# A change to a kernel

A Trainium2 kernel in Tile for eight cores. Each change is traced through the code before it is run; then its result is given, and at the end why.

## The reference

~~~python
import numpy as np
import jax
import jax.numpy as jnp
def _softmax(x, axis=-1):
    return jax.nn.softmax(x, axis=axis)
def _gelu(x):
    return jax.nn.gelu(x, approximate=True)
def _silu(x):
    return jax.nn.silu(x)
def _sigmoid(x):
    return jax.nn.sigmoid(x)
def _layernorm(x, axis=-1, eps=1e-05):
    m = jnp.mean(x, axis=axis, keepdims=True)
    v = jnp.var(x, axis=axis, keepdims=True)
    return (x - m) / jnp.sqrt(v + eps)
def _scatter_add(tgt, idx, src, axis=0):
    return tgt.at[idx].add(src)
def _segment_sum(src, seg, n):
    return jax.ops.segment_sum(src, seg, n)
kernel_name = 'mk_seq_preln_d1_jaxref_r8_c0f5d7'
def setup_float32(seed: int=0):
    np.random.seed(seed)
    _w = jnp.asarray
    def _L0_attn_setup():
        import jax, jax.numpy as jnp
        import numpy as np
        EPS = 1e-08
        def log_g(x):
            return jnp.where(x >= 0, jnp.log(jax.nn.relu(x) + 0.5 + EPS), -jax.nn.softplus(-x) + EPS)
        key = jax.random.key(0)
        k_x, k_w = jax.random.split(key)
        B, S, D, H = (8, 512, 128, 128)
        x_t = jax.random.normal(k_x, (B, S, D), dtype=jnp.float32)
        std = np.sqrt(2.0 / (5.0 * (3 * H)))
        W = jax.random.normal(k_w, (3 * H, D), dtype=jnp.float32) * std
        return {'x_t': x_t, 'W': W}
    _L0_attn_in = _L0_attn_setup()
    def _L0_ffn_setup():
        import jax, jax.numpy as jnp
        import numpy as np
        B, S, D, E, F = (2, 256, 128, 8, 512)
        key = jax.random.key(0)
        k1, k2, k3, k4 = jax.random.split(key, 4)
        x = jax.random.normal(k1, (B, S, D), dtype=jnp.float32)
        gate_w = jax.random.normal(k2, (E, D), dtype=jnp.float32) * 0.02
        w1 = jax.random.normal(k3, (E, D, F), dtype=jnp.float32) * 0.02
        w2 = jax.random.normal(k4, (E, F, D), dtype=jnp.float32) * 0.02
        return {'x': x, 'gate_w': gate_w, 'w1': w1, 'w2': w2}
    _L0_ffn_in = _L0_ffn_setup()
    _d = {'L0_attn_x_t': _L0_attn_in['x_t'], 'L0_attn_W': _L0_attn_in['W'], 'L0_ffn_gate_w': _L0_ffn_in['gate_w'], 'L0_ffn_w1': _L0_ffn_in['w1'], 'L0_ffn_w2': _L0_ffn_in['w2']}
    _x0 = _d['L0_attn_x_t']
    _d['L0_attn_x_t'] = jax.random.normal(jax.random.fold_in(jax.random.key(0), 1), (16, 256, 128), dtype=_x0.dtype)
    del _x0
    return _d
def reference_float32(L0_attn_x_t, L0_attn_W, L0_ffn_gate_w, L0_ffn_w1, L0_ffn_w2):
    def _L0_attn_ref(x_t, W):
        import jax, jax.numpy as jnp
        import numpy as np
        EPS = 1e-08
        def log_g(x):
            return jnp.where(x >= 0, jnp.log(jax.nn.relu(x) + 0.5 + EPS), -jax.nn.softplus(-x) + EPS)
        H = W.shape[0] // 3
        gates = jnp.einsum('bsd,hd->bsh', x_t, W)
        f_gate = gates[..., :H]
        i_gate = gates[..., H:2 * H]
        hidden = gates[..., 2 * H:]
        diff = jax.nn.softplus(-f_gate) - jax.nn.softplus(-i_gate)
        log_f = -jax.nn.softplus(diff)
        log_i = -jax.nn.softplus(-diff)
        log_tilde_h = log_g(hidden)
        log_values = log_i + log_tilde_h
        log_coeffs = log_f
        a_star = jnp.cumsum(log_coeffs + EPS, axis=1)
        log_h0_plus_b_star = jax.lax.cumlogsumexp(log_values - a_star, axis=1)
        h_t = jnp.exp(a_star + log_h0_plus_b_star)
        return h_t
    def _L0_ffn_ref(x, gate_w, w1, w2):
        import jax, jax.numpy as jnp
        import numpy as np
        B, S, D, E, F = (2, 256, 128, 8, 512)
        b, s, d = x.shape
        n_experts = w1.shape[0]
        tokens = x.reshape(-1, d)
        logits = tokens @ gate_w.T
        expert_ids = jnp.argmax(logits, axis=-1)
        dispatch = jax.nn.one_hot(expert_ids, n_experts, dtype=tokens.dtype)
        h = jnp.einsum('td,edf->etf', tokens, w1)
        h = jax.nn.gelu(h, approximate=False)
        out_e = jnp.einsum('etf,efd->etd', h, w2)
        out = jnp.einsum('etd,te->td', out_e, dispatch)
        return out.reshape(b, s, d)
    x = L0_attn_x_t
    x = x + _L0_attn_ref(_layernorm(x, axis=-1), L0_attn_W)
    x = x + _L0_ffn_ref(_layernorm(x, axis=-1), L0_ffn_gate_w, L0_ffn_w1, L0_ffn_w2)
    return x
_drawn_inputs = setup_float32
def setup_float32(seed=0):
    import zlib
    import numpy as np
    out = dict(_drawn_inputs(seed))
    spreads = {}
    factors = {}
    for name, (base, spread) in spreads.items():
        noise = np.random.default_rng([zlib.crc32(name.encode()), seed]).standard_normal(out[name].shape)
        drawn = base * np.exp(spread * noise) if base else spread * noise
        out[name] = jnp.asarray(drawn.astype(out[name].dtype))
    for name, factor in factors.items():
        out[name] = (out[name] * factor).astype(out[name].dtype)
    return out
def setup_inputs():
    return {k: jnp.asarray(v).astype(jnp.bfloat16) for k, v in setup_float32(0).items()}
def reference(**inputs):
    out = reference_float32(**{k: v.astype(jnp.float32) for k, v in inputs.items()})
    return jax.tree.map(lambda v: v.astype(jnp.bfloat16), out)
~~~

## The kernel

This version passes the check below.

~~~python
import concourse.bass as bass
from concourse import mybir
from concourse.libnrt import PhysicalAddress
from concourse.replica_groups import get_dma_mask_from_physical, logical_to_physical_core_id
AF = mybir.ActivationFunctionType
OP = mybir.AluOpType
AX = mybir.AxisListType
BF = mybir.dt.bfloat16
F16 = mybir.dt.float16
F32 = mybir.dt.float32
U32 = mybir.dt.uint32
I32 = mybir.dt.int32
ET = mybir.EngineType
B, S, D, E, F = 16, 256, 128, 8, 512
T = 4
C = 64
NS = E * C
NX = D + E + 1
LN_EPS = 1e-05
EPS = 1e-08
def mask_to_root(arm, r):
    base = arm.logical - arm.logical % 8
    node = arm.node_id_4
    return get_dma_mask_from_physical(logical_to_physical_core_id(base + r, node), logical_to_physical_core_id(base, node))
def input_shard_spec():
    return {"L0_attn_x_t": (("core_a", "core_b", "hbm"), None, None)}
def kernel(tc, ins, outs):
    nc = tc.nc
    out = outs[0]
    x_in = ins["L0_attn_x_t"]
    w_in = ins["L0_attn_W"]
    gw_in = ins["L0_ffn_gate_w"]
    w1_in = ins["L0_ffn_w1"]
    w2_in = ins["L0_ffn_w2"]
    with (
        tc.sbuf_pool(name="const", bufs=1) as cp,
        tc.sbuf_pool(name="work", bufs=8) as wp,
        tc.tile_pool(name="psa", bufs=3, space=bass.MemoryType.PSUM) as psa,
        tc.tile_pool(name="psb", bufs=2, space=bass.MemoryType.PSUM) as psb,
        tc.tile_pool(name="psr", bufs=1, space=bass.MemoryType.PSUM) as psr,
        tc.tile_pool(name="psx", bufs=2, space=bass.MemoryType.PSUM) as psx,
    ):
        x = cp.tile([128, 2, 2, D], BF, name="x")
        gw = cp.tile([E, D], BF, name="gw")
        xv = x_in[:, :, :].rearrange("b (p j) d -> b p j d", j=2)
        nc.sync.dma_start(out=x[:, 0], in_=xv[0])
        nc.scalar.dma_start(out=x[:, 1], in_=xv[1])
        wT = cp.tile([128, 3, 128], BF, name="wT")
        nc.sync.dma_start_transpose(out=wT[:].rearrange("d c p -> d (c p)"), in_=w_in[:, :])
        nc.sync.dma_start(out=gw[:], in_=gw_in[:, :])
        w1 = cp.tile([128, E, F], BF, name="w1")
        w2 = cp.tile([128, E, 4, D], BF, name="w2")
        for e in range(0, E, 4):
            nc.sync.dma_start(out=w1[:, e : e + 4], in_=w1_in[e : e + 4, :, :].rearrange("e d f -> d e f"))
            nc.sync.dma_start(out=w2[:, e : e + 4], in_=w2_in[e : e + 4, :, :].rearrange("e (p c) d -> p e c d", c=4))
        eps = cp.tile([128, 1], F32, name="eps")
        mhalf = cp.tile([128, 2], F32, name="mhalf")
        onesb = cp.tile([128, 128], BF, name="onesb")
        many = cp.tile([128, 128], BF, name="many")
        ident = cp.tile([128, 128], BF, name="ident")
        identh = cp.tile([128, 128], F16, name="identh")
        aug = cp.tile([128, 2, NX], F32, name="aug")
        tri = cp.tile([128, 128], BF, name="tri")
        iota8 = cp.tile([128, 2, E], F32, name="iota8")
        base = cp.tile([1, 2, E], BF, name="base")
        iotas = cp.tile([128, NS], F16, name="iotas")
        iotap = cp.tile([128, 4], F32, name="iotap")
        every = [cp.tile([128, 8, 2, D], BF, name=f"every{b}") for b in range(2)]
        nc.vector.memset(onesb[:], 1.0)
        nc.vector.memset(eps[:], LN_EPS)
        nc.vector.memset(many[:], 128.0)
        nc.vector.memset(mhalf[:], -0.5)
        for i in range(2):
            nc.vector.memset(aug[:, i, D + E : NX], (-1.0 if i == 0 else 1.0) / D)
        nc.gpsimd.affine_select(out=ident[:], in_=onesb[:], compare_op=OP.is_equal, fill=0.0, base=0,
                                pattern=[[-1, 128]], channel_multiplier=1)
        nc.gpsimd.affine_select(out=tri[:], in_=onesb[:], compare_op=OP.is_gt, fill=0.0, base=0,
                                pattern=[[1, 128]], channel_multiplier=-1)
        nc.gpsimd.iota(iota8[:], pattern=[[0, 2], [1, E]], base=0, channel_multiplier=0, allow_small_or_imprecise_dtypes=True)
        nc.gpsimd.iota(base[:], pattern=[[0, 2], [C, E]], base=0, channel_multiplier=0, allow_small_or_imprecise_dtypes=True)
        nc.gpsimd.iota(iotas[:], pattern=[[1, NS]], base=0, channel_multiplier=0, allow_small_or_imprecise_dtypes=True)
        nc.gpsimd.iota(iotap[:], pattern=[[2 * C, 4]], base=0, channel_multiplier=1, allow_small_or_imprecise_dtypes=True)
        for b in range(2):
            nc.gpsimd.memset(every[b][:].bitcast(F32), 0.0)
        nc.gpsimd.tensor_copy(aug[:, 0, 0:D], ident[:])
        nc.gpsimd.tensor_copy(identh[:], ident[:])
        st = cp.tile([128, 4, 6], F32, name="st")
        mv = cp.tile([128, 4, 2], F32, name="mv")
        sd = cp.tile([128, 4], F32, name="sd")
        rs = cp.tile([128, 4], F32, name="rs")
        xn = cp.tile([128, 4, D], BF, name="xn")
        xnT = [cp.tile([128, S], BF, name=f"xnT{b}") for b in range(2)]
        sp = [cp.tile([128, 2, S], F32, name=f"sp{b}") for b in range(2)]
        dd = [cp.tile([128, S], F32, name=f"d{b}") for b in range(2)]
        gsum = cp.tile([E, 1], F32, name="gsum")
        gm = cp.tile([E, 1], F32, name="gm")
        gwc = cp.tile([E, D], F32, name="gwc")
        xr = cp.tile([128, 4, 128], F32, name="xr")
        fg = [cp.tile([128, S], F32, name=f"fg{b}") for b in range(2)]
        sh = [cp.tile([128, S], F32, name=f"sh{b}") for b in range(2)]
        gg = [cp.tile([128, S], F32, name=f"gg{b}") for b in range(2)]
        v = [cp.tile([128, S], F32, name=f"v{b}") for b in range(2)]
        hT = [cp.tile([128, S], F32, name=f"hT{b}") for b in range(2)]
        res = [cp.tile([128, 2, D], BF, name=f"res{b}") for b in range(2)]
        m8 = [cp.tile([128, 2, 8], F32, name=f"m8{b}") for b in range(2)]
        i8 = [cp.tile([128, 2, 8], U32, name=f"i8{b}") for b in range(2)]
        mask = [cp.tile([128, 2, E], BF, name=f"mask{b}") for b in range(2)]
        tie = [cp.tile([128, 2], BF, name=f"tie{b}") for b in range(2)]
        prod = [cp.tile([128, 2, E], F32, name=f"prod{b}") for b in range(2)]
        slot = [cp.tile([128, 2], F32, name=f"slot{b}") for b in range(2)]
        slot16 = [cp.tile([128, 2], F16, name=f"slot16{b}") for b in range(2)]
        lg = [cp.tile([128, 2, E + 1], F32, name=f"lg{b}") for b in range(2)]
        sq = cp.tile([128, D], BF, name="sq")
        ss = [cp.tile([128, 2], F32, name=f"ss{b}") for b in range(2)]
        vs = [cp.tile([128, 2], F32, name=f"vs{b}") for b in range(2)]
        rs2 = [cp.tile([128, 2], F32, name=f"rs2{b}") for b in range(2)]
        xc = [cp.tile([128, 2, D], BF, name=f"xc{b}") for b in range(2)]
        P = [cp.tile([128, 2, NS], BF, name=f"P{b}") for b in range(2)]
        xs = [[cp.tile([128, NS // n], BF, name=f"xs{b}{i}") for i in range(n)] for b, n in ((0, 2), (1, 2))]
        srow = [cp.tile([128, S], F16, name=f"srow{b}") for b in range(2)]
        PT = [[cp.tile([128, S], BF, name=f"PT{b}{q}") for q in range(4)] for b in range(2)]
        most = cp.tile([1, 1], I32, name="most")
        warm = cp.tile([128, 1], F32, name="warm")
        def stats(b):
            for j in range(2):
                nc.vector.bn_stats(st[:, 2 * b + j], x[:, b, j])
        def spread(b):
            for j in range(2):
                nc.vector.bn_aggr(mv[:, 2 * b + j], st[:, 2 * b + j])
            bs = slice(2 * b, 2 * b + 2)
            nc.scalar.activation(sd[:, bs], mv[:, bs, 1], AF.Sqrt, bias=eps[:])
        def inverse(b):
            bs = slice(2 * b, 2 * b + 2)
            nc.vector.reciprocal(rs[:, bs], sd[:, bs])
        def normed(b, j, eng, pn):
            t = 2 * b + j
            eng.tensor_scalar(xn[:, t], x[:, b, j], mv[:, t, 0:1], rs[:, t : t + 1], op0=OP.subtract, op1=OP.mult)
            nc.tensor.transpose(pn[:, j], xn[:, t], ident[:])
        def gates(b, pn):
            nc.vector.tensor_copy(xnT[b][:].rearrange("d (p j) -> d j p", j=2), pn[:])
            g = psa.tile([128, 2, S], F32, tag="pa", name="gfi")
            for c in range(2):
                nc.tensor.matmul(g[:, c], lhsT=wT[:, c], rhs=xnT[b][:], start=True, stop=True)
            nc.scalar.activation(sp[b][:], g[:], AF.Softplus, scale=-1.0)
        def drive(b, gh):
            nc.vector.scalar_tensor_tensor(gg[b][:], gh[b][:], 0.5 + EPS, sh[b][:], op0=OP.add, op1=OP.max)
        def weigh(b, eng):
            eng.scalar_tensor_tensor(v[b][:], fg[b][:], 1.0, gg[b][:], op0=OP.subtract, op1=OP.mult)
        def scan(b):
            nc.vector.tensor_tensor_scan(hT[b][:], fg[b][:], v[b][:], 0.0, op0=OP.mult, op1=OP.add)
        def add_state(b):
            for j in range(2):
                hj = hT[b][:].rearrange("d (p j) -> d j p", j=2)[:, j]
                nc.tensor.matmul(x1[b][:, j], lhsT=hj, rhs=aug[:, 1], start=False, stop=j == 1)
        def logits(b):
            nc.vector.tensor_copy(lg[b][:], x1[b][:, :, D:NX])
        def peak(b):
            for j in range(2):
                nc.vector.max(m8[b][:, j], lg[b][:, j, 0:E])
        def squares(b, j):
            nc.scalar.activation(sq[:], x1[b][:, j, 0:D], AF.Square, bias=lg[b][:, j, E : E + 1], accum_out=ss[b][:, j : j + 1])
        def variance(b, js, eng):
            eng.tensor_scalar(vs[b][:, js], ss[b][:, js], 1.0 / D, LN_EPS, op0=OP.mult, op1=OP.add)
        def rstd(b, js):
            nc.gpsimd.tensor_tensor(rs2[b][:, js], vs[b][:, js], mhalf[:, js], op=OP.pow)
        def onehot(b):
            nc.vector.tensor_tensor(mask[b][:], lg[b][:, :, 0:E], m8[b][:, :, 0:1].to_broadcast([128, 2, E]), op=OP.is_equal)
        def ties(b):
            nc.vector.tensor_tensor(tie[b][:], m8[b][:, :, 0], m8[b][:, :, 1], op=OP.is_equal)
        t = {}
        def first(b):
            pool, tag = ((psr, "pr"), (psb, "pb"))[b]
            rk = t["rk", b] = pool.tile([128, 4, E], F32, tag=tag, name="rk")
            nc.tensor.matmul(rk[:, 0:2], lhsT=onesb[0:1, :], rhs=base[:], start=True, stop=False)
        def rank(b):
            rk = t["rk", b]
            nc.tensor.matmul(rk[:, 0:2], lhsT=tri[:], rhs=mask[b][:], start=False, stop=False)
            nc.tensor.matmul(rk[:, 1], lhsT=onesb[:], rhs=mask[b][:, 0], start=False, stop=b == 0)
            if b == 1:
                for i in range(2):
                    for j in range(2):
                        nc.tensor.matmul(rk[:, 2 + i], lhsT=onesb[:], rhs=mask[i][:, j], start=False, stop=False)
                for i in range(2):
                    nc.tensor.matmul(rk[:, 2 + i, 0:2], lhsT=many[:], rhs=tie[i][:], start=False, stop=i == 1)
        def centre(b):
            for j in range(2):
                nc.scalar.activation(xc[b][:, j], x1[b][:, j, 0:D], AF.Identity, bias=lg[b][:, j, E : E + 1])
        def pick(b):
            nc.vector.tensor_tensor(prod[b][:], mask[b][:], t["rk", b][:, 0:2], op=OP.mult)
        def place(b):
            nc.vector.tensor_reduce(slot[b][:], prod[b][:], axis=AX.X, op=OP.add)
        def place16(b):
            nc.vector.tensor_copy(slot16[b][:], slot[b][:])
        def spread_slots(b):
            psl = t["psl", b] = psr.tile([128, 2, 128], F32, tag="pr", name="psl")
            for j in range(2):
                nc.tensor.matmul(psl[:, j], lhsT=slot16[b][:, j : j + 1].to_broadcast([128, 128]), rhs=identh[:], start=True, stop=True)
        def slotrow(b, eng):
            if eng is nc.scalar:
                eng.copy(srow[b][:], t["psl", b][:].rearrange("p t q -> p (t q)"))
            else:
                eng.tensor_copy(srow[b][:], t["psl", b][:].rearrange("p t q -> p (t q)"))
        def sortmat(b, j):
            nc.vector.tensor_scalar(P[b][:, j], iotas[:], slot[b][:, j : j + 1], rs2[b][:, j : j + 1], op0=OP.is_equal, op1=OP.mult)
        def gather(b, j):
            if j == 0:
                if b == 0:
                    t["xs", b] = [psa.tile([128, NS // 2], F32, tag="pa", name="pxs")[:] for _ in range(2)]
                else:
                    pxs = psb.tile([128, NS], F32, tag="pb", name="pxs")
                    t["xs", b] = [pxs[:, i * 256 : (i + 1) * 256] for i in range(2)]
                    t["xs", b, "all"] = pxs
            if b == 0:
                for i in range(2):
                    nc.tensor.matmul(t["xs", b][i], lhsT=xc[b][:, j], rhs=P[b][:, j, i * 256 : (i + 1) * 256], start=j == 0, stop=j == 1)
            else:
                nc.tensor.matmul(t["xs", b, "all"][:], lhsT=xc[b][:, j], rhs=P[b][:, j], start=j == 0, stop=j == 1)
        def sorted_rows(b, i, eng):
            if eng is nc.scalar:
                eng.copy(xs[b][i][:], t["xs", b][i])
            else:
                eng.tensor_copy(xs[b][i][:], t["xs", b][i])
        def unsortmat(b, q):
            nc.vector.tensor_scalar(PT[b][q][:], srow[b][:], iotap[:, q : q + 1], None, op0=OP.is_equal)
        def up(b, q):
            h = t["h", b, q] = psa.tile([128, 2, 4, C], F32, tag="pa", name="h")
            for k in range(2):
                e = 2 * q + k
                n = E // len(xs[b])
                for c in range(4):
                    nc.tensor.matmul(h[:, k, c], lhsT=w1[:, e, c::4], rhs=xs[b][e // n][:, (e % n) * C : (e % n + 1) * C],
                                     start=True, stop=True)
        def act(b, q):
            g = t["g", b, q] = wp.tile([128, 2, 4, C], BF, name="g")
            nc.scalar.activation(g[:], t["h", b, q][:], AF.Gelu)
        def down(b, q):
            pool, tag = ((psb, "pb"), (psb, "pb"), (psr, "pr"), (psb, "pb"))[q]
            o = t["o", b, q] = pool.tile([128, D], F32, tag=tag, name="o")
            for c in range(4):
                for k in range(2):
                    nc.tensor.matmul(o[k * C : (k + 1) * C], lhsT=t["g", b, q][:, k, c], rhs=w2[:, 2 * q + k, c], start=c == 0, stop=c == 3)
        def outb(b, q):
            ob = t["ob", b, q] = wp.tile([128, D], BF, name="ob")
            nc.vector.tensor_copy(ob[:], t["o", b, q][:])
        def back(b, q):
            for j in range(2):
                nc.tensor.matmul(x1[b][:, j, 0:D], lhsT=PT[b][q][:, j * 128 : (j + 1) * 128], rhs=t["ob", b, q][:],
                                 start=False, stop=q == 3 and j == 1, skip_group_check=True)
        def result(b, eng):
            if eng is nc.scalar:
                eng.copy(res[b][:], x1[b][:, :, 0:D])
            else:
                eng.tensor_copy(res[b][:], x1[b][:, :, 0:D])
        def largest():
            nc.vector.tensor_reduce(most[:], t["rk", 1][0:1, 2:4].rearrange("p b e -> p (b e)"), axis=AX.X, op=OP.max)
        def every_expert():
            xa = cp.tile([128, 4, D], BF, name="xa")
            xaT = cp.tile([128, 4, 128], BF, name="xaT")
            mf = cp.tile([128, 4, E], F32, name="mf")
            acc = cp.tile([128, 4, D], F32, name="acc")
            for b in range(2):
                for j in range(2):
                    u = 2 * b + j
                    nc.tensor.matmul(x1[b][:, j], lhsT=xr[:, u], rhs=aug[:, 0], start=j == 0, stop=False)
                add_state(b)
                nc.vector.tensor_copy(acc[:, 2 * b : 2 * b + 2], x1[b][:, :, 0:D])
                for j in range(2):
                    nc.vector.max_index(i8[b][:, j], m8[b][:, j], lg[b][:, j, 0:E])
                nc.vector.tensor_tensor(mf[:, 2 * b : 2 * b + 2], iota8[:], i8[b][:, :, 0:1].to_broadcast([128, 2, E]), op=OP.is_equal)
                for j in range(2):
                    u = 2 * b + j
                    nc.vector.tensor_scalar(xa[:, u], xc[b][:, j], rs2[b][:, j : j + 1], None, op0=OP.mult)
                    pa = psb.tile([128, 128], BF, tag="pb", name="pa")
                    nc.tensor.transpose(pa[:], xa[:, u], ident[:])
                    nc.vector.tensor_copy(xaT[:, u], pa[:])
            for e in range(E):
                ga = wp.tile([128, 4, 4, 128], BF, name="ga")
                for c in range(4):
                    ha = psa.tile([128, 4, 128], F32, tag="pa", name="ha")
                    nc.tensor.matmul(ha[:], lhsT=w1[:, e, c::4], rhs=xaT[:], start=True, stop=True)
                    nc.scalar.activation(ga[:, c], ha[:], AF.Gelu)
                for u in range(4):
                    oa = psb.tile([128, D], F32, tag="pb", name="oa")
                    for c in range(4):
                        nc.tensor.matmul(oa[:], lhsT=ga[:, c, u], rhs=w2[:, e, c], start=c == 0, stop=c == 3)
                    nc.vector.scalar_tensor_tensor(acc[:, u], oa[:], mf[:, u, e : e + 1], acc[:, u], op0=OP.mult, op1=OP.add)
            for b in range(2):
                nc.gpsimd.tensor_copy(res[b][:], acc[:, 2 * b : 2 * b + 2])
        def busy(n, pool=psa, tag="pa"):
            pb = pool.tile([128, 512], F32, tag=tag, name="busy")
            for _ in range(n):
                nc.tensor.matmul(pb[:], lhsT=ident[:], rhs=x[:].rearrange("p b j d -> p (b j d)"), start=True, stop=True)
        with tc.manual_schedule(engines={ET.PE, ET.Activation, ET.DVE}):
            pxr = psx.tile([128, 4, 128], BF, tag="px", name="pxr")
            for b in range(2):
                for j in range(2):
                    nc.tensor.transpose(pxr[:, 2 * b + j], x[:, b, j], ident[:])
            pn = [psb.tile([128, 2, 128], BF, tag="pb", name="pn") for b in range(2)]
            stats(0)
            spread(0)
            stats(1)
            nc.scalar.copy(xr[:], pxr[:])
            inverse(0)
            spread(1)
            normed(0, 0, nc.vector, pn[0])
            normed(0, 1, nc.vector, pn[0])
            inverse(1)
            normed(1, 0, nc.vector, pn[1])
            normed(1, 1, nc.vector, pn[1])
            gates(0, pn[0])
            gates(1, pn[1])
            nc.vector.tensor_reduce(gsum[:], gw[:], axis=AX.X, op=OP.add)
            nc.vector.tensor_scalar(gm[:], gsum[:], 1.0 / D, None, op0=OP.mult)
            nc.vector.tensor_scalar(gwc[:], gw[:], gm[:], None, op0=OP.subtract)
            gh = [psb.tile([128, S], F32, tag="pb", name="gh") for b in range(2)]
            for b in range(2):
                nc.tensor.matmul(gh[b][:], lhsT=wT[:, 2], rhs=xnT[b][:], start=True, stop=True)
            pg = psr.tile([128, E], F32, tag="pr", name="pg")
            nc.tensor.transpose(pg[:], gwc[:], aug[0:E, 0, 0:E])
            busy(1)
            nc.vector.tensor_copy(aug[:, 0, D : D + E], pg[:])
            nc.vector.tensor_scalar(aug[:, 1, 0 : D + E], aug[:, 0, 0 : D + E], -1.0, None, op0=OP.mult)
            for b in range(2):
                nc.vector.tensor_tensor(dd[b][:], sp[b][:, 0], sp[b][:, 1], op=OP.subtract)
            x1 = []
            for b in range(2):
                xl = psx.tile([128, 2, NX], F32, tag="px", name="x1")
                for j in range(2):
                    nc.tensor.matmul(xl[:, j], lhsT=xr[:, 2 * b + j], rhs=aug[:, 0], start=j == 0, stop=False)
                x1.append(xl)
            for b in range(2):
                nc.scalar.activation(sh[b][:], gh[b][:], AF.Sigmoid)
            for b in range(2):
                nc.scalar.activation(fg[b][:], dd[b][:], AF.Sigmoid, scale=-1.0)
            nc.scalar.activation(warm[:], eps[:], AF.Gelu)
            drive(0, gh)
            drive(1, gh)
            weigh(0, nc.vector)
            weigh(1, nc.vector)
            scan(0)
            scan(1)
            busy(2)
            add_state(0)
            add_state(1)
            plan = [
                (19.90, logits, 0), (20.12, peak, 0), (20.40, onehot, 0), (20.495, variance, 0, slice(0, 1), nc.vector), (20.57, logits, 1),
                (20.65, ties, 0), (20.78, peak, 1), (20.93, variance, 0, slice(1, 2), nc.vector), (21.00, pick, 0), (21.09, onehot, 1),
                (21.22, place, 0), (21.25, ties, 1), (21.50, sortmat, 0, 0), (21.83, sortmat, 0, 1), (22.20, pick, 1), (22.28, place16, 0),
                (22.41, place, 1), (22.60, sortmat, 1, 0), (22.93, sortmat, 1, 1), (23.25, place16, 1), (23.32, largest),
                (24.30, sorted_rows, 1, 0, nc.vector), (24.31, sorted_rows, 1, 1, nc.vector), (24.45, slotrow, 1, nc.vector),
                (24.50, unsortmat, 0, 0), (24.60, unsortmat, 0, 1), (24.70, unsortmat, 0, 2), (24.80, unsortmat, 0, 3),
                (25.40, outb, 0, 0), (25.50, outb, 0, 1), (25.60, outb, 0, 2), (25.65, outb, 0, 3),
                (25.70, unsortmat, 1, 0), (25.71, unsortmat, 1, 1), (25.72, unsortmat, 1, 2), (25.73, unsortmat, 1, 3),
                (27.40, result, 0, nc.vector), (27.80, outb, 1, 0), (28.00, outb, 1, 1), (28.20, outb, 1, 2), (28.40, outb, 1, 3),
                (20.13, squares, 0, 0), (20.47, squares, 0, 1), (20.82, squares, 1, 0), (21.16, squares, 1, 1), (21.51, centre, 0), (22.00, centre, 1),
                (20.60, rstd, 0, slice(0, 1)), (21.05, rstd, 0, slice(1, 2)), (21.70, variance, 1, slice(0, 2), nc.gpsimd), (21.80, rstd, 1, slice(0, 2)),
                (22.70, sorted_rows, 0, 0, nc.scalar), (22.71, sorted_rows, 0, 1, nc.scalar), (23.20, slotrow, 0, nc.scalar),
                (23.35, act, 0, 0), (23.60, act, 0, 1), (24.10, act, 0, 2), (24.95, act, 0, 3), (25.10, act, 1, 0),
                (25.20, act, 1, 1), (26.35, act, 1, 2), (26.50, act, 1, 3), (29.50, result, 1, nc.scalar),
                (20.35, first, 0), (20.36, first, 1), (20.60, rank, 0), (20.70, busy, 1), (21.29, rank, 1), (21.50, busy, 1),
                (21.90, gather, 0, 0), (22.30, gather, 0, 1), (22.65, spread_slots, 0), (22.80, busy, 1),
                (23.10, up, 0, 0), (23.40, up, 0, 1), (23.60, gather, 1, 0), (23.65, gather, 1, 1), (23.90, up, 0, 2), (24.35, spread_slots, 1),
                (24.40, up, 0, 3), (24.70, up, 1, 0), (24.90, up, 1, 1), (26.30, up, 1, 2),
                (25.30, down, 0, 0), (25.31, down, 0, 1), (25.55, down, 0, 2), (25.62, down, 0, 3), (26.40, up, 1, 3),
                (26.80, back, 0, 0), (26.90, back, 0, 1), (27.00, back, 0, 2), (27.10, back, 0, 3),
                (27.50, down, 1, 0), (27.60, down, 1, 1), (27.90, down, 1, 2), (28.10, down, 1, 3),
                (28.70, back, 1, 0), (28.80, back, 1, 1), (28.90, back, 1, 2), (29.00, back, 1, 3),
            ]
            for _, stage, *args in sorted(plan, key=lambda p: p[0]):
                stage(*args)
            n = nc.values_load(most[0:1, 0:1], engines=[ET.PE, ET.Activation, ET.DVE, ET.Pool], min_val=0, max_val=S + S * 128)
        with tc.If(n > C, preferred_fallthrough_block=False):
            every_expert()
        with tc.collective(replica_groups=[list(range(8))], shared_outs=[every[0][:], every[1][:]], sems=2) as cc:
            sems = cc.sems
            for arm in tc.SwitchCoreId([ET.Pool], n=256):
                me = arm.logical % 8
                if me == 0:
                    total = 0
                    for r in range(1, 8):
                        total += bin(mask_to_root(arm, r)).count("1")
                    cc.wait_entry_barrier(synchronizes=[every[0][:], every[1][:]])
                    for b in range(2):
                        cc.wait_inc(sems[b], total, acquire=[every[b][:]])
                else:
                    root = PhysicalAddress.from_phys(logical_to_physical_core_id(arm.logical - me, arm.node_id_4), node_id=arm.node_id_4)
                    for b in range(2):
                        cc.remote_dma(every[b][:, me], res[b][:], remote_sem=sems[b], pid=root.pnc, routing_id=root.rid,
                                      dma_engine_mask=mask_to_root(arm, me))
        ov = out[:, :, :].rearrange("(r b) (p j) d -> b p r j d", r=8, j=2)
        for b in range(2):
            eng = nc.sync if b == 0 else nc.scalar
            eng.dma_start(out=ov[b][:, 0], in_=res[b][:])
            eng.dma_start(out=ov[b][:, 1:4], in_=every[b][:, 1:4])
            eng.dma_start(out=ov[b][:, 4:8], in_=every[b][:, 4:8])
~~~

## The check

Each version is built for the chip and then run in the instruction-level simulator with its race detector on. The run must end, and the outputs must be finite and agree with the reference within bounds. A version can fail by a data race, a semaphore race, a deadlock, NaN or inf, wrong values, a read of memory that it has not written, or a refusal by the build. The simulator fills memory that was never written with NaN and refuses most reads of bytes that still belong to an earlier tile. Tile gives a tile its slot at its first write; tiles of one tag take their slots in the order in which the code first writes them, while other ready work may be reordered; a deadlock over slots is found when the kernel is built.

## Change 1, to the kernel above

~~~diff
--- before.py
+++ after.py
@@ -59,6 +59,7 @@
         many = cp.tile([128, 128], BF, name="many")
         ident = cp.tile([128, 128], BF, name="ident")
         identh = cp.tile([128, 128], F16, name="identh")
+        cent = cp.tile([128, 128], BF, name="cent")
         aug = cp.tile([128, 2, NX], F32, name="aug")
         tri = cp.tile([128, 128], BF, name="tri")
         iota8 = cp.tile([128, 2, E], F32, name="iota8")
@@ -74,6 +75,7 @@
             nc.vector.memset(aug[:, i, D + E : NX], (-1.0 if i == 0 else 1.0) / D)
         nc.gpsimd.affine_select(out=ident[:], in_=onesb[:], compare_op=OP.is_equal, fill=0.0, base=0,
                                 pattern=[[-1, 128]], channel_multiplier=1)
+        nc.gpsimd.tensor_scalar(cent[:], ident[:], 1.0 / D, None, op0=OP.subtract)
         nc.gpsimd.affine_select(out=tri[:], in_=onesb[:], compare_op=OP.is_gt, fill=0.0, base=0,
                                 pattern=[[1, 128]], channel_multiplier=-1)
         nc.gpsimd.iota(iota8[:], pattern=[[0, 2], [1, E]], base=0, channel_multiplier=0, allow_small_or_imprecise_dtypes=True)
@@ -88,7 +90,10 @@
         mv = cp.tile([128, 4, 2], F32, name="mv")
         sd = cp.tile([128, 4], F32, name="sd")
         rs = cp.tile([128, 4], F32, name="rs")
-        xn = cp.tile([128, 4, D], BF, name="xn")
+        hi = cp.tile([128, 4], BF, name="hi")
+        lo = cp.tile([128, 4], BF, name="lo")
+        xcT = [cp.tile([128, 2, 128], F32, name=f"xcT{b}") for b in range(2)]
+        xrb = cp.tile([128, 4, 128], BF, name="xrb")
         xnT = [cp.tile([128, S], BF, name=f"xnT{b}") for b in range(2)]
         sp = [cp.tile([128, 2, S], F32, name=f"sp{b}") for b in range(2)]
         dd = [cp.tile([128, S], F32, name=f"d{b}") for b in range(2)]
@@ -132,12 +137,23 @@
         def inverse(b):
             bs = slice(2 * b, 2 * b + 2)
             nc.vector.reciprocal(rs[:, bs], sd[:, bs])
-        def normed(b, j, eng, pn):
-            t = 2 * b + j
-            eng.tensor_scalar(xn[:, t], x[:, b, j], mv[:, t, 0:1], rs[:, t : t + 1], op0=OP.subtract, op1=OP.mult)
-            nc.tensor.transpose(pn[:, j], xn[:, t], ident[:])
+            with nc.allow_low_precision(reason="lo holds what hi rounds away"):
+                nc.vector.reciprocal(hi[:, bs], sd[:, bs])
+            nc.vector.tensor_tensor(lo[:, bs], rs[:, bs], hi[:, bs], op=OP.subtract)
+        def turned(b, px):
+            for j in range(2):
+                nc.tensor.transpose(px[:, j], x[:, b, j], ident[:])
+            nc.scalar.copy(xrb[:, 2 * b : 2 * b + 2], px[:])
+        def centred(b, pc):
+            nc.tensor.matmul(pc[:], lhsT=cent[:], rhs=xrb[:, 2 * b : 2 * b + 2], start=True, stop=True)
+        def spread_inverse(b, pn):
+            for part in (hi, lo):
+                for j in range(2):
+                    u = 2 * b + j
+                    nc.tensor.matmul(pn[:, j], lhsT=part[:, u : u + 1].to_broadcast([128, 128]), rhs=ident[:],
+                                     start=part is hi and j == 0, stop=part is lo and j == 1, skip_group_check=True)
         def gates(b, pn):
-            nc.vector.tensor_copy(xnT[b][:].rearrange("d (p j) -> d j p", j=2), pn[:])
+            nc.vector.tensor_tensor(xnT[b][:].rearrange("d (p j) -> d j p", j=2), xcT[b][:], pn[:], op=OP.mult)
             g = psa.tile([128, 2, S], F32, tag="pa", name="gfi")
             for c in range(2):
                 nc.tensor.matmul(g[:, c], lhsT=wT[:, c], rhs=xnT[b][:], start=True, stop=True)
@@ -291,22 +307,25 @@
             for _ in range(n):
                 nc.tensor.matmul(pb[:], lhsT=ident[:], rhs=x[:].rearrange("p b j d -> p (b j d)"), start=True, stop=True)
         with tc.manual_schedule(engines={ET.PE, ET.Activation, ET.DVE}):
-            pxr = psx.tile([128, 4, 128], BF, tag="px", name="pxr")
-            for b in range(2):
-                for j in range(2):
-                    nc.tensor.transpose(pxr[:, 2 * b + j], x[:, b, j], ident[:])
-            pn = [psb.tile([128, 2, 128], BF, tag="pb", name="pn") for b in range(2)]
+            px = [psx.tile([128, 2, 128], BF, tag="px", name="pxr") for b in range(2)]
+            pc = [psa.tile([128, 2, 128], F32, tag="pa", name="pc") for b in range(2)]
+            pn = [psb.tile([128, 2, 128], F32, tag="pb", name="pn") for b in range(2)]
+            nc.scalar.activation(warm[:], eps[:], AF.Sqrt)
             stats(0)
+            turned(0, px[0])
             spread(0)
             stats(1)
-            nc.scalar.copy(xr[:], pxr[:])
+            turned(1, px[1])
+            spread(1)
+            centred(0, pc[0])
             inverse(0)
-            spread(1)
-            normed(0, 0, nc.vector, pn[0])
-            normed(0, 1, nc.vector, pn[0])
+            nc.vector.tensor_copy(xcT[0][:], pc[0][:])
+            spread_inverse(0, pn[0])
+            centred(1, pc[1])
+            nc.scalar.copy(xcT[1][:], pc[1][:])
             inverse(1)
-            normed(1, 0, nc.vector, pn[1])
-            normed(1, 1, nc.vector, pn[1])
+            spread_inverse(1, pn[1])
+            nc.gpsimd.tensor_copy(xr[:], xrb[:])
             gates(0, pn[0])
             gates(1, pn[1])
             nc.vector.tensor_reduce(gsum[:], gw[:], axis=AX.X, op=OP.add)
~~~

### Trace

1. The hunks, in order.
 - New SBUF tile `cent` [128,128] BF.
 - `cent` is filled on GpSimd from `ident`.
 - `xn` goes; `hi`, `lo` [128,4] BF, `xcT[b]` [128,2,128] F32 and `xrb` [128,4,128] BF come.
 - `normed` goes; `inverse` also makes `hi` and `lo`; `turned`, `centred` and `spread_inverse` are new; `gates` multiplies `xcT[b]` by `pn` where it copied.
 - The opening schedule: `pxr` becomes two tiles of tag "px", two `pc` tiles join tag "pa", `pn` becomes F32 in tag "pb", `warm` gets an early Sqrt, and `xr` is filled by GpSimd from `xrb`.

2. `cent`: `nc.gpsimd.tensor_scalar(cent[:], ident[:], 1.0 / D, None, op0=OP.subtract)`. `ident` is written by the `affine_select` directly above, SBUF to SBUF, so no PSUM operand reaches GpSimd. The values are 1 - 1/128 = 127/128, seven significant bits, and -1/128, a power of two. Both are exact in bf16. The matrix is symmetric, so the transpose of the stationary operand changes nothing.

3. Removed names. `xn` was used only in `normed` and in its transpose; `xnT` is another list. All four `normed` calls are gone. The mean `mv[:, t, 0]` loses its reader, harmlessly; `mv[:, bs, 1]` still feeds Sqrt. `pxr` survives only as a name string. Nothing dangles.

4. `turned(0)`: j=0 and j=1 transpose `x[:, 0, j]` into `px[:, 0]` and `px[:, 1]`. Input and output are both BF, as a PE transpose requires. Then `nc.scalar.copy(xrb[:, 0:2], px[:])` evacuates 256 columns. `turned(1)` fills `xrb[:, 2:4]` from a second bank. Together they write every column of `xrb` before `nc.gpsimd.tensor_copy(xr[:], xrb[:])`. The bf16 inputs pass through exactly, so `xr` holds the values that it held before.

5. `centred(0)`: out[d, (j,p)] = sum over k of cent[k,d] * xrb[k,j,p], which is x minus its mean over D, for 2*128 = 256 columns. The output is 1 KiB of F32 in one bank. Products accumulate in F32, and `xcT` is F32, so the only bf16 rounding left for the centred values themselves is at `xnT`, where `xn` was rounded before.

6. Is `hi + lo` good enough? `hi` is the reciprocal rounded to bf16, and `lo = rs - hi` is rounded to bf16 in turn. The remaining relative error is about 2^-17, far under the rounding of `xnT`. The bf16 reciprocal sits inside `nc.allow_low_precision`. The output of `tensor_tensor` to bf16 is an elementwise write, not an accumulation. The columns agree: `bs` is 0:2 then 2:4, and u = 2b+j reads exactly those. A few bf16 roundings of `xnT` may go the other way, which could only matter for a token almost tied between experts.

7. Do the accumulation flags in `spread_inverse` lose a partial sum? The order is hi j=0 with start, hi j=1 without, lo j=0 without, lo j=1 with stop. The Trainium skill's page on PSUM says that a first matmul clears the written bits of the whole 2 KiB bank over the quadrants it writes, and a later one overwrites where the bit is clear and adds where it is set. So hi j=0 clears the bank and sets columns 0-127. Then hi j=1 finds 128-255 clear and overwrites; lo j=0 and lo j=1 find their columns set and add. Had start been given at j=1 too, j=0's bits would have been cleared, but `part is hi and j == 0` prevents that. M is 128, so all four quadrants are covered.

8. The value of each product: lhsT[k,m] = part[k] for every m, rhs is the identity, so out[m,n] = part[n]. Every row d holds the reciprocal for token p along the columns, the orientation that `xcT` [d,j,p] needs. The zero-step stationary operand has the form that `spread_slots` uses, and its step lies within the range the skill gives for a weight load. The weights are bf16 on both sides.

9. `gates`: `tensor_tensor` takes `xcT[b]` from SBUF and `pn` from PSUM. The limit is one PSUM tensor input for VectorE, and there is one. The output view `d (p j) -> d j p` is [128,2,128], equal to both inputs, and keeps token 2p+j at its column, as the old copy did.

10. PSUM slots. Banks remain 3+2+1+2 = 8. Tag "pa": pc0 and pc1 take two slots, gfi0 the third, gfi1 needs pc0's, and the busy tile needs pc1's. pc0's reader, the vector copy to `xcT[0]`, and pc1's, the scalar copy to `xcT[1]`, both stand before `gates`. Tag "pb": gh0 and gh1 reuse pn0 and pn1, whose readers are the multiplies in `gates(0)` and `gates(1)`, both earlier. Tag "px": x1[0] and x1[1] reuse px0 and px1, read in `turned`. No tile asks for a slot whose release comes later.

11. Could fixed engine order make a cycle? PE: transposes 0, transposes 1, centred 0, spread_inverse 0, centred 1, spread_inverse 1, gates. ACT: Sqrt warm, copy xrb0, sd0, copy xrb1, sd1, copy xcT[1], softplus. DVE: statistics 0, statistics 1, inverse 0, copy xcT[0], inverse 1, multiplies. Each cross-engine need points to something earlier in the code: DVE's copy of pc0 follows `centred(0)`, ACT's copy of pc1 follows `centred(1)`. GpSimd is outside the manual schedule; its copy of `xr` needs only the two ACT copies, and the x1 matmuls wait on it. No cycle appears.

12. `warm`: Sqrt writes it, Gelu writes it later on the same engine, and nobody reads it. `eps`, its input, is memset before. On operands with differing start quadrants, every new Vector operand starts at partition 0.

13. Same-bank access across engines: `pc[0]` is read by DVE and `pc[1]` by ACT, in separate padded banks, and each `px` tile is its own bank. The fallback `every_expert` reads `xr`, still wholly written. SBUF growth is about 2.3 KiB per partition.

14. Weighing: no fault follows from a printed line. The riskiest access is the four-matmul group into `pn`, which `start=part is hi and j == 0` makes a correct overwrite-then-add. What remains is a builder check on the new operands, or a routing flip from rounding, neither of which the lines show. The forecast is that the version passes.

Verdict before the run: it passes the check (chance of passing: 87 in 100).

### Result

The version passed the check.

## Why change 1 passed

A near version gave wrong values:

~~~text
AssertionError: relative error 1.014771e-01 > 2e-2
assert 0.10147714251176869 < 0.02
~~~

From that version to this one:

~~~diff
--- before.py
+++ after.py
@@ -152,5 +152,5 @@
                     u = 2 * b + j
                     nc.tensor.matmul(pn[:, j], lhsT=part[:, u : u + 1].to_broadcast([128, 128]), rhs=ident[:],
-                                     start=part is hi, stop=part is lo, skip_group_check=True)
+                                     start=part is hi and j == 0, stop=part is lo and j == 1, skip_group_check=True)
         def gates(b, pn):
             nc.vector.tensor_tensor(xnT[b][:].rearrange("d (p j) -> d j p", j=2), xcT[b][:], pn[:], op=OP.mult)
@@ -311,4 +311,5 @@
             pc = [psa.tile([128, 2, 128], F32, tag="pa", name="pc") for b in range(2)]
             pn = [psb.tile([128, 2, 128], F32, tag="pb", name="pn") for b in range(2)]
+            nc.scalar.activation(warm[:], eps[:], AF.Sqrt)
             stats(0)
             turned(0, px[0])
~~~

The place most likely to break is the four-matmul group in `spread_inverse`, where both column halves of `pn[b]` share one bank. The tile is [128, 2, 128] F32, 1 KiB per partition. The Trainium skill's PSUM page gives the deciding rule: a first matmul clears the written bits, not the data, of the whole 2 KiB bank over the quadrants it writes; a later matmul adds where the bit is set and overwrites where it is clear.

With `start=part is hi and j == 0` only the first matmul clears. hi j=1 then overwrites its 128 clear columns, and both `lo` matmuls add, so every column holds hi + lo.

The near version had `start=part is hi`, true at j=0 and j=1. The second start cleared the bits of columns 0-127, so lo j=0 overwrote `hi` there with the small residue, while j=1 kept its sum. Half the tokens of each batch row (token 2p) were then scaled by about nothing before the gates. That gives finite wrong values, matching `relative error 1.014771e-01 > 2e-2`. `skip_group_check=True` stands in both versions.

The near diff also adds the early `nc.scalar.activation(warm[:], eps[:], AF.Sqrt)`, but that result is later overwritten by the Gelu `warm` and never read, so it cannot account for the values.

On a chip. No chip run of this version is shown, and a pass in the simulator leaves that open.

The trace in hindsight. The forecast was right. Step 7 decided it: it ran the four matmuls through the written bits and named the very fault of the near version, a start at j=1 clearing j=0's bits. The pass settles the two doubts left in step 14: the builder accepted the new operands, and rounding, with any routing flip from it, stayed within the bounds. The early `warm` Sqrt was rightly found unread in step 12.

To carry over. When a change accumulates several column ranges of one PSUM bank in interleaved order, check that only the first matmul into that bank and quadrant carries `start`, since a second one makes the next addition to an earlier range overwrite it.
